# A change to a kernel

A Trainium2 kernel in raw Bass. Each change is traced through the code before it is run; then its result is given, and at the end why.

## The inputs

The reference program's inputs, by name, type and shape:

~~~text
x: float32 [8, 256, 128]
ctx_1024: float32 [8, 1601, 128]
L0_xattn_Wq: float32 [128, 1024]
L0_xattn_Wk: float32 [128, 1024]
L0_xattn_Wv: float32 [128, 1024]
L0_xattn_Wo: float32 [1024, 128]
L0_ffn_gate_weight: float32 [8, 128]
L0_ffn_W1: float32 [8, 128, 512]
L0_ffn_b1: float32 [8, 512]
L0_ffn_W2: float32 [8, 512, 128]
L0_ffn_b2: float32 [8, 128]
L0_ffn_Ws1: float32 [128, 512]
L0_ffn_bs1: float32 [512]
L0_ffn_Ws2: float32 [512, 128]
L0_ffn_bs2: float32 [128]
L1_xattn_Wq: float32 [128, 128]
L1_xattn_bq: float32 [128]
L1_xattn_Wk: float32 [128, 128]
L1_xattn_bk: float32 [128]
L1_xattn_Wv: float32 [128, 128]
L1_xattn_bv: float32 [128]
L1_xattn_Wr: float32 [128, 128]
L1_xattn_br: float32 [128]
L1_ffn_base_W: float32 [128, 128]
L1_ffn_base_b: float32 [128]
L1_ffn_shared_A: float32 [16, 128]
L1_ffn_shared_B: float32 [128, 16]
L1_ffn_routed_A: float32 [6, 16, 128]
L1_ffn_routed_B: float32 [6, 128, 16]
L1_ffn_router_W: float32 [6, 128]
L1_ffn_router_b: float32 [6]
~~~

## The kernel

This version passes the check below. Parts that the changes do not touch are left out, as marked.

~~~python
import concourse.bass as bass
from concourse import mybir
from contextlib import ExitStack
import math
F32 = mybir.dt.float32
F32R = mybir.dt.float32r
BF16 = mybir.dt.bfloat16
U32 = mybir.dt.uint32
ACT = mybir.ActivationFunctionType
ALU = mybir.AluOpType
AX = mybir.AxisListType
P = 128
B, S, D = 8, 256, 128
N = 1601
H, HD = 16, 64
NC = -(-N // P)
# ... lines 17 to 20 left out
def at(it, per, first):
    return first if it is None else it * per + first
# ... lines 23 to 37 left out
def attention_0(nc, x, ctx_in, wq, wk, wv, wo, XS, ident):
    G8 = H // 2
    STEPS = 2 * NC
    SLOTS = 4 * STEPS
    STAGES = 2 * B
    PIECES = [(0, 402), (402, 400), (802, 400), (1202, 400)]
# ... lines 44 to 55 left out
    def prep_slots(group):
        early = []
        if group == 0:
            early += [("cT", i) for i in range(3)] + [("cxT", 3)] + [("mask", i) for i in range(4)]
        early += [("q", i) for i in range(4)]
        vs = [("v", c) for c in range(NC)]
        for u in range(UNITS * 4):
            early.append(("max", u))
            if u in V_AFTER:
                early.append(vs.pop(0))
        slots = [[] for _ in range(SLOTS)]
        for n, item in enumerate(early):
            slots[n * MAX_END // len(early)].append(item)
        for i in range(2):
            slots[SHIFTS[i]].append(("shift", i))
        for i in range(2):
            slots[DIAG[i]].append(("diag", i))
        for i in range(4):
            slots[SPREAD[i]].append(("spread", i))
        assert len(vs) == len(LATE_V)
        for n, item in zip(LATE_V, vs):
            slots[n].append(item)
        return slots
    PREP = [sum(map(len, prep_slots(g))) - 4 for g in range(2)]
    def first_use(c):
        n = PREP[0]
        for s in range(c):
            n += (TAIL if s else 0) + (PREP[(s + 1) % 2] if s + 1 < STAGES else 0)
# ... lines 84 to 86 left out
    def numbered(slots, use):
        out = []
        for slot in slots:
            row = []
            for kind, i in slot:
                takes = kind not in ("recip", "shift", "diag")
                row.append((kind, i, use if takes else None))
                use += takes
            out.append(row)
        return out
    def plan(c, tail, prep):
        slots = [[] for _ in range(SLOTS)]
        if tail:
            slots[3].append(("den", 0))
            slots[7].append(("den", 1))
            for i in range(8):
                slots[RECIP[i]].append(("recip", i))
            slots[PROJ].append(("proj", 0))
        if prep:
            slots = [a + b for a, b in zip(slots, prep_slots((c + 1) % 2))]
        return numbered(slots, first_use(c))
    with ExitStack() as es:
# ... lines 109 to 113 left out
        cT = [[sb(f"cT_{part}{i}", [P, NC * P], F32R) for part in ("hi", "lo")] for i in range(2)]
# ... lines 115 to 117 left out
        shift = sb("shift", [P, G8 * S])
        probs = sb("probs", [P, 4, 4 * S])
        den = sb("den", [P, G8 * S])
# ... lines 121 to 168 left out
        def filled(eng, it, use):
            eng.wait_ge(bank_full[use % BANKS], at(it, PER_TURN // BANKS, use // BANKS + 1))
        def taken(eng, it, use):
            eng.wait_ge(bank_free[use % BANKS], at(it, PER_TURN // BANKS, use // BANKS + 1))
        def stages(eng, body):
            body(None, 0)
            with eng.Fori(0, 3) as it:
                for c in range(1, 5):
                    body(it, c)
            for c in range(13, STAGES):
                body(None, c)
# ... lines 180 to 185 left out
        def flags(it, c):
            return c > 0 or it is not None, it is not None or c + 1 < STAGES
        def use_of(slots, kind, index):
            return [use for slot in slots for k, i, use in slot if (k, i) == (kind, index)][0]
        def the_plan(it, c):
            return plan(c, *flags(it, c))
        def prologue_items():
            return [item for slot in numbered(prep_slots(0), 0) for item in slot]
        def prep_use(it, c, kind, index):
            return use_of([prologue_items()] if c < 0 else the_plan(it, c), kind, index)
# ... lines 196 to 198 left out
        def _(sp):
# ... lines 200 to 214 left out
            def body(it, c):
                if c % 2 == 0 and (it is not None or c < STAGES - 2):
                    transposed, scanned = at(it, 26, c // 2 * 13 + 4), at(it, 4, c // 2 * 2 + 1)
                    sp.wait_ge(hi_done, transposed)
                    sp.nop(nofuse=True)
                    sp.wait_ge(col_done, scanned)
                    load_context(at(it, 2, c // 2 + 1))
                    if c > 0:
                        taken(sp, it, use_of(the_plan(it, c), "proj", 0))
                    load_residual(at(it, 2, c // 2 + 1), (c // 2 + 1) % 2)
            stages(sp, body)
        @block.gpsimd
        def _(pool):
# ... lines 228 to 238 left out
            def body(it, c):
                for j in range(2, STEPS):
                    half = den[:, (j % 2) * 4 * S:(j % 2 + 1) * 4 * S]
                    if j < 4:
                        so_far = probs[:, buffer(c, j - 2), :]
                        if c > 0:
                            filled(pool, it, use_of(the_plan(it, c), "den", j - 2))
                    else:
                        so_far = half
                        pool.wait_ge(den_added, at(it, 4 * (STEPS - 2), c * (STEPS - 2) + j - 3))
                    pool.wait_ge(probs_done, steps_of(it, c, j + 1))
                    nc.gpsimd.tensor_tensor(half, so_far, probs[:, buffer(c, j), :], ALU.add).then_inc(den_added, 1)
                    if c > 0 and j == NORM_STEP:
                        normalise(it, c)
            stages(pool, body)
            normalise(None, STAGES)
        @block.tensor
        def _(pe):
# ... lines 257 to 278 left out
            def item(it, c, kind, i, use):
                bank, s = use % BANKS, c + 1
                if use >= BANKS:
                    taken(pe, it, use - BANKS)
                out = X[:, bank, :]
                if kind in ("cT", "cxT"):
# ... lines 285 to 291 left out
                elif kind == "mask":
                    pe.wait_ge(flag_done, at(it, 8, s // 2 * 4 + i + 1))
                    off, w = PIECES[i]
                    last = nc.tensor.matmul(out[:, :w], ones_b[:, :], c_flag[:, off:off + w], start=True, stop=True)
                elif kind == "q":
# ... lines 297 to 300 left out
                elif kind == "v":
                    last = split_product(out, cT[s // 2 % 2], Wv, slice(i * P, (i + 1) * P),
                                         slice(s % 2 * G8 * HD, (s % 2 + 1) * G8 * HD))
                elif kind == "max":
                    off, w = PIECES[i % 4]
                    last = nc.tensor.matmul(out[:, :w], Q[s % 2][0][:, i // 4 * P:(i // 4 + 1) * P],
                                            cT[s // 2 % 2][0][:, off:off + w], start=True, stop=True)
                elif kind == "spread":
# ... lines 309 to 313 left out
                elif kind == "den":
                    pe.wait_ge(den_added, at(it, 4 * (STEPS - 2), c * (STEPS - 2) - 1 + i))
                    for k in range(2):
                        for odd in range(2):
                            h = 4 * i + 2 * k + odd
                            last = nc.tensor.matmul(out[HD * odd:HD * odd + HD, k * S:(k + 1) * S], ones[:, :],
                                                    den[:, h * S:(h + 1) * S], start=True, stop=True)
                elif kind == "proj":
# ... lines 322 to 328 left out
            def qk(it, c, j, pair):
# ... lines 330 to 332 left out
                split_product(Sc[:, pair, :], cT[c // 2 % 2], Q[c % 2],
                              slice(j // 2 * P, (j // 2 + 1) * P), slice(first * S, (first + 2) * S))\
                    .then_inc(scores_done, 1)
            def pv(it, c, j, pair):
                if pair == 0:
# ... lines 338 to 340 left out
                    if j == 2 * (NC - BANKS):
                        for use in range(first_use(c) - BANKS, first_use(c)):
                            taken(pe, it, use)
# ... lines 344 to 352 left out
            def body(it, c):
                tail, prep = flags(it, c)
                slots = the_plan(it, c)
                for j in range(STEPS):
                    for part in range(4):
                        if part == 1:
                            pv(it, c, j, 0)
                            pv(it, c, j, 1)
                        elif part > 1 and j + 2 < STEPS:
                            qk(it, c, j + 2, part - 2)
                        elif part > 1 and prep:
                            qk(it, c + 1, j + 2 - STEPS, part - 2)
                        for kind, i, use in slots[4 * j + part]:
                            if use is not None:
                                item(it, c, kind, i, use)
            for kind, i, use in prologue_items():
                if use is not None:
                    item(None, -1, kind, i, use)
# ... lines 371 to 373 left out
            stages(pe, body)
            for n, kind in enumerate(("den", "den", "proj")):
                item(None, STAGES, kind, n % 2, first_use(STAGES) + n)
        @block.scalar
        def _(act):
# ... lines 379 to 387 left out
            def item(it, c, kind, i, use):
                bank, s = None if use is None else use % BANKS, c + 1
                if kind == "diag":
                    act.wait_ge(shift_steps, at(it, 20, 5 * s + 2))
                    for u in range(4 * i, 4 * i + 4):
                        nc.scalar.activation(shift_diag[:, u, :], ident[:, :], ACT.Copy,
                                             scale=neg_max[:, s % 2, u:u + 1]).then_inc(diag_done, 1)
                if kind not in ("cT", "cxT", "q", "v", "spread", "den"):
                    return
                if kind == "den" and (c > 1 or it is not None):
                    act.wait_ge(norm_done, at(it, 4, c - 1))
                filled(act, it, use)
                if kind in ("cT", "cxT"):
                    w = min(4, NC - 4 * i) * P
                    nc.scalar.activation(cT[s // 2 % 2][0][:, i * 512:i * 512 + w], X[:, bank, :w], ACT.Copy)\
                      .then_inc(hi_done, 1)
                    if kind == "cxT":
                        nc.scalar.activation(xnT[0][:, :], X[:, bank, w:w + S], ACT.Copy).then_inc(hi_done, 1)
                elif kind == "q":
                    nc.scalar.activation(Q[s % 2][0][:, i * 512:(i + 1) * 512], X[:, bank, :], ACT.Copy)\
                      .then_inc(hi_done, 1)
                elif kind == "v":
                    nc.scalar.activation(V[:, s % 2, i, :], X[:, bank, :], ACT.Copy).then_inc(bank_free[bank], 1)
                elif kind == "spread":
                    if c >= 0:
                        act.wait_ge(shifted, shifts_of(it, c, STEPS - 2 + i // 2, i % 2 + 1))
                    nc.scalar.activation(shift[:, i * 512:(i + 1) * 512], X[:, bank, :], ACT.Copy)\
                      .then_inc(bank_free[bank], 1)
                elif kind == "den":
                    nc.scalar.activation(rden[:, i * 512:(i + 1) * 512], X[:, bank, :], ACT.Copy)\
                      .then_inc(bank_free[bank], 1)
# ... lines 419 to 428 left out
            def body(it, c):
                tail, prep = flags(it, c)
                slots = the_plan(it, c)
                for j in range(STEPS):
                    if tail and j == 0:
                        copy_outT(it, c, 0)
                        copy_outT(it, c, 1)
                    if j + 1 < STEPS:
                        exp(it, c, j + 1)
                    elif prep:
                        exp(it, c + 1, 0)
                    for slot in slots[4 * j:4 * j + 4]:
                        for kind, i, use in slot:
                            item(it, c, kind, i, use)
            for kind, i, use in prologue_items():
                item(None, -1, kind, i, use)
            exp(None, 0, 0)
            stages(act, body)
            copy_outT(None, STAGES, 0)
            copy_outT(None, STAGES, 1)
            for i in range(2):
                item(None, STAGES, "den", i, first_use(STAGES) + i)
        @block.vector
        def _(dve):
# ... lines 453 to 483 left out
            def item(it, c, kind, i, use):
                s = c + 1
                b, pb = s // 2, s // 2 % 2
                bank = None if use is None else use % BANKS
                if kind in ("cT", "cxT"):
# ... lines 489 to 499 left out
                    last = low_part(it, cT[pb][1][:, cols], cT[pb][0][:, cols],
# ... lines 501 to 504 left out
                    nc.vector.tensor_scalar(c_flag[:, cols], f32(cT[pb][0][:, cols]), 0.0, None, ALU.not_equal)\
                      .then_inc(flag_done, 1)
                elif kind == "mask":
                    off, w = PIECES[i]
                    filled(dve, it, use)
                    nc.vector.tensor_scalar(mask_row[:, off:off + w], X[:, bank, :w], 0.0, MASKED,
                                            ALU.is_equal, ALU.mult).then_inc(bank_free[bank], 1)
                elif kind == "q":
# ... lines 513 to 515 left out
                elif kind == "max":
                    off, w = PIECES[i % 4]
                    filled(dve, it, use)
                    dve.nop(nofuse=True)
                    nc.vector.tensor_tensor_reduce(out=X[:, bank, :w], in0=X[:, bank, :w],
                                                   in1=mask_row[:, off:off + w], scale=1.0, scalar=-3e38,
                                                   op0=ALU.add, op1=ALU.max, accum_out=maxes[:, s % 2, i:i + 1])\
                      .then_inc(bank_free[bank], 1)
                elif kind == "shift":
                    half = UNITS // 2
                    units = slice(i * half, (i + 1) * half)
                    uses = [prep_use(it, c, "max", m) for m in range(4 * half * i, 4 * half * (i + 1))]
                    for use in [max(u for u in uses if u % BANKS == k) for k in range(BANKS)]:
                        taken(dve, it, use)
# ... lines 530 to 542 left out
                elif kind == "recip":
                    if i % 4 == 0:
                        taken(dve, it, use_of(the_plan(it, c), "den", i // 4))
                    part = rden[:, i * P:(i + 1) * P]
                    nc.vector.reciprocal(part, part).then_inc(recip_done, 1)
                elif kind == "proj":
# ... lines 549 to 554 left out
                    else:
                        taken(dve, it, use_of(the_plan(it, c - 1), "proj", 0))
                        out = XS[:, bass.ds(at(it, 4, 2 * ((c - 1) // 2)), 2), :]
                    nc.vector.tensor_tensor(out, acc[:, pb, :, :], psum, ALU.add).then_inc(bank_free[bank], 1)
            def subtract(it, c, j, pair):
                dve.wait_ge(scores_done, shifts_of(it, c, j, pair + 1))
                if pair == 0:
                    if j < 2:
                        for quarter in (2 * j, 2 * j + 1):
                            taken(dve, it, prep_use(it, c - 1, "spread", quarter))
# ... lines 565 to 569 left out
                nc.vector.tensor_tensor(probs[:, buffer(c, j), pair * 2 * S:(pair + 1) * 2 * S],
                                        Sc[:, pair, :],
                                        shift[:, first:first + 2 * S], ALU.add).then_inc(shifted, 1)
            def body(it, c):
                tail, prep = flags(it, c)
                slots = the_plan(it, c)
                for n in range(SLOTS):
                    j, part = n // 4, n % 4
                    if part >= 2:
                        if j + 2 < STEPS:
                            subtract(it, c, j + 2, part - 2)
                        elif prep:
                            subtract(it, c + 1, j + 2 - STEPS, part - 2)
                    for kind, i, use in slots[n]:
                        item(it, c, kind, i, use)
            for kind, i, use in prologue_items():
                item(None, -1, kind, i, use)
# ... lines 587 to 589 left out
            stages(dve, body)
            last = first_use(STAGES)
            taken(dve, None, last)
            taken(dve, None, last + 1)
# ... lines 594 to 596 left out
            item(None, STAGES, "proj", 0, last + 2)
def moe_0(nc, gate_w, w1, b1, w2, b2, ws1, bs1, ws2, bs2, XS, ident):
# ... lines 599 to 608 left out
    with ExitStack() as es:
# ... lines 610 to 640 left out
        before = sb("before", [P, P], BF16)
# ... lines 642 to 671 left out
        def experts(eng, body):
            body(None, 0)
            body(None, 1)
            with eng.Fori(0, E // 2 - 1) as it:
# ... lines 676 to 681 left out
        def _(sp):
# ... lines 683 to 701 left out
            def body(it, c):
                sp.wait_ge(w_split, at(it, 8, 4 * c))
                e = at(it, 2, c)
                load_weights(c + 1, w1[e, :, :], w2[e, :, :])
                if it is not None or c > 1:
                    sp.wait_ge(y_taken, at(it, 2 * TG, c * TG))
                load_gate(c + 1, e)
            body(None, 1)
            with sp.Fori(0, E // 2 - 1) as it:
# ... lines 711 to 713 left out
        def _(pool):
# ... lines 715 to 724 left out
            def split(it, c):
                pool.wait_ge(w_loaded[c % 2], at(it, 32, 32 * (c // 2 + 1)))
                if it is not None or c >= 2:
                    pool.wait_ge(down_done, step_of(it, c - 1, 0))
                for n, (raw, W) in enumerate(((w1_raw, W1), (w2_raw, W2))):
# ... lines 730 to 734 left out
            def body(it, c):
                if c < E:
                    split(it, c + 1)
                for tg in range(TG):
                    if c > 0:
                        cols = acc[:, tg * 512:(tg + 1) * 512]
                        pool.wait_ge(y_taken, at(it, 2 * TG, c * TG + tg + 1))
                        if c > 1:
                            pool.wait_ge(added, at(it, 2 * TG, (c - 2) * TG + tg + 1))
                        nc.gpsimd.tensor_tensor(cols, cols, gated[:, tg % 2, :], ALU.add).then_inc(added, 1)
# ... lines 745 to 747 left out
        def _(pe):
# ... lines 749 to 764 left out
            def up(it, c, k):
# ... lines 766 to 768 left out
                if it is not None or c * STEPS + k >= 4:
# ... lines 770 to 775 left out
            def down(it, c, k):
                tg, fc = k // FC, k % FC
                pe.wait_ge(lo_done, step_of(it, c, k + 1))
                if fc == 0 and (it is not None or c * TG + tg >= 2):
# ... lines 780 to 785 left out
            def body(it, c):
                for k in range(STEPS):
                    up(it, c, k)
                    if k >= LAG:
                        down(it, c, k - LAG)
                    elif c > 0:
                        down(it, c - 1, STEPS + k - LAG)
                    if c == 0:
                        if k < ROUNDS:
                            pe.wait_ge(counted, 3 * (k + 1))
                            nc.tensor.matmul(R[:, 1, 0:3], ones_b[:, :], above[:, :], start=True, stop=True)\
                              .then_inc(summed, 1)
                        else:
                            pe.wait_ge(ties_ready, 2)
                            nc.tensor.matmul(R[:, 0, 0:1], ones_b[:, :], n_greater[:, :], start=True, stop=True)
                            nc.tensor.matmul(R[:, 0, P:2 * P], ones_b[:, :], equal[:, :], start=True, stop=True)
                            nc.tensor.matmul(R[:, 0, 2 * P:3 * P], before[:, :], equal[:, :], start=True,
                                             stop=True).then_inc(ties_summed, 1)
                            pe.wait_ge(gate_ready, 1)
                            nc.tensor.transpose(R[:, 1, P:2 * P], gate[:, :], ident[:, :]).then_inc(gateT_filled, 1)
# ... lines 806 to 816 left out
        def _(act):
# ... lines 818 to 825 left out
            def body(it, c):
                for k in range(STEPS):
                    act.wait_ge(up_done, step_of(it, c, k + 1))
                    if it is not None or c * STEPS + k >= 4:
                        act.wait_ge(lo_done, step_of(it, c, k - 3))
                    col = at(it, 2 * FC, c * FC + k % FC)
                    act.nop(nofuse=True)
                    nc.scalar.activation(h[:, k % 4, :], U[:, k % 4, :], ACT.Gelu_apprx_tanh,
                                         bias=smallT[:, bass.ds(col, 1)]).then_inc(gelu_done, 1)
            experts(act, body)
        @block.vector
        def _(dve):
# ... lines 838 to 902 left out
            def cut(it, c, k):
                dve.wait_ge(gelu_done, step_of(it, c, k + 1))
                if it is not None or c * STEPS + k >= 4:
# ... lines 906 to 924 left out
            def body(it, c):
                for k in range(STEPS):
                    if c == 0:
                        if k > 0 and k <= ROUNDS:
                            narrow(k - 1)
                        if k < ROUNDS:
                            count()
                        else:
                            tie_counts()
                            select()
                    cut(it, c, k)
                    if k % FC == FC - 1:
                        if k >= FC:
                            take_y(it, c, k // FC - 1)
                        elif c > 0:
                            take_y(it, c - 1, TG - 1)
# ... lines 941 to 943 left out
                dve.wait_ge(accT_filled, g + 1)
                rows = XS[:, 4 * g:4 * g + 4, :]
                nc.vector.tensor_tensor(rows, rows, U[:, g, :].rearrange("p (t d) -> p t d", d=D), ALU.add)\
                  .then_inc(accT_added, 1)
def attention_1(nc, ctx_in, wq, bq, wk, bk, wv, bv, wr, br, XS, ident):
    STEPS = (NC + 1) // 2
    SLOTS = 2 * STEPS
    STAGES = B
# ... lines 952 to 980 stand in the diff
        def sb(name, shape, dt=F32):
            return es.enter_context(nc.sbuf_tensor("b_" + name, shape, dt))
        def sem(name):
            return es.enter_context(nc.semaphore("b_" + name))
        xn = sb("xn", [P, TILES, D])
        squares = sb("squares", [P, TILES, D])
        stats = sb("stats", [P, 2, TILES])
        xT = [sb("xT_hi", [P, B * S], F32R), sb("xT_lo", [P, B * S], F32R)]
# ... lines 989 to 999 left out
        cT = [sb("cT_hi", [P, NC * P], F32R), sb("cT_lo", [P, NC * P], F32R)]
# ... lines 1001 to 1009 left out
        den = sb("den", [P, 2 * S])
# ... lines 1011 to 1030 left out
        shift_steps = sem("shift_steps")
        scores_done, probs_done, pv_done = sem("scores_done"), sem("probs_done"), sem("pv_done")
        den_added, norm_done = sem("den_added"), sem("norm_done")
        block = es.enter_context(nc.Block())
        TURN = first_use(3) - first_use(1)
        assert TURN % 2 == 0
        def filled(eng, it, use):
            eng.wait_ge(bank_full[use % 2], at(it, TURN // 2, use // 2 + 1))
        def taken(eng, it, use):
# ... lines 1040 to 1051 stand in the diff
            return at(it, 2 * STEPS, c * STEPS + first)
        def before_in_buffer(it, c, j):
            if j >= 4:
                return step_of(it, c, j - 3)
            return step_of(it, c - 1, (j + 4 if j < 3 else 3) + 1)
        def rows_of(j, k):
            return LAST if 2 * j + k == NC - 1 else P
        def chunks_of(j):
            return min(2, NC - 2 * j)
        @block.sync
        def _(sp):
            for i, w in enumerate((wq, wk, wr, wv)):
                sp.dma_start(w_raw[:, i, :], w).then_inc(w_loaded, 16)
            for i, b in enumerate((bq, bk, br)):
                sp.dma_start(b_rows[i:i + 1, :], b.rearrange("(a d) -> a d", a=1)).then_inc(w_loaded, 16)
            sp.dma_start(bv_row[:, :], bv.rearrange("(a d) -> a d", a=1)).then_inc(w_loaded, 16)
            sp.wait_ge(consts, 1)
            def load(dst, b, loaded):
                sp.dma_start(dst[:, 0:NC - 1, :],
                             ctx_in[b, 0:(NC - 1) * P, :].rearrange("(c p) d -> p c d", p=P)).then_inc(loaded, 16)
                sp.dma_start(dst[0:LAST, NC - 1, :], ctx_in[b, (NC - 1) * P:N, :]).then_inc(loaded, 16)
            def load_for_transposes(it, s):
                sp.wait_ge(c_hi_done, at(it, 8, 4 * s))
                load(c_in[:, :, :], at(it, 2, s), c_in_loaded)
            load(c_in[:, :, :], 0, c_in_loaded)
# ... lines 1077 to 1087 stand in the diff
            nc.gpsimd.memset(ones[:, :], 1.0).then_inc(consts, 1)
            nc.gpsimd.memset(ones_b[:, :], 1.0).then_inc(consts, 1)
            def body(it, c):
                for j in range(1, STEPS - 1):
                    pool.wait_ge(probs_done, step_of(it, c, j + 1))
                    if j == 1:
                        if c > 0:
                            filled(pool, it, [u for s in the_plan(it, c) for k, i, u in s if k == "den"][0])
                        first = probs[:, 0, :]
                    else:
                        pool.wait_ge(den_added, at(it, 2 * (STEPS - 2), c * (STEPS - 2) + j - 1))
                        first = den[:, :]
                    nc.gpsimd.tensor_tensor(den[:, :], first, probs[:, j % 4, :], ALU.add).then_inc(den_added, 1)
            stages(pool, body)
        @block.tensor
        def _(pe):
# ... lines 1104 to 1116 left out
            def split_product(out, a, b, cols_a, cols_b, stop=True):
                nc.tensor.matmul(out, a[0][:, cols_a], b[0][:, cols_b], start=True, stop=False)
                nc.tensor.matmul(out, a[0][:, cols_a], b[1][:, cols_b], start=False, stop=False)
                return nc.tensor.matmul(out, a[1][:, cols_a], b[0][:, cols_b], start=False, stop=stop)
            for g in range(4):
                pe.wait_ge(xT_done, g + 1)
                if g >= 2:
                    pe.wait_ge(q_done, g - 1)
                split_product(PV[:, g % 2, :], Wq, xT, slice(0, D), slice(g * 512, (g + 1) * 512)).then_inc(q_filled, 1)
# ... lines 1126 to 1132 stand in the diff
                if kind == "cT":
                    pe.wait_ge(c_in_loaded, at(it, 64, 32 * (s + 1)))
                    for ch in range(4 * i, min(4 * i + 4, NC)):
                        last = nc.tensor.transpose(out[:, ch % 4 * P:(ch % 4 + 1) * P], c_in[:, ch, :],
                                                   ident[:, :])
                elif kind == "angle":
                    off, w = PIECES[i]
                    last = split_product(out[:, :w], Wkr, cT, slice(0, D), slice(off, off + w))
                elif kind == "max":
                    off, w = PIECES[i % 4]
# ... lines 1143 to 1146 left out
                    last = nc.tensor.matmul(out[:, :w], Qs[s % 2][0][:, i // 4 * P:(i // 4 + 1) * P],
                                            K[s % 2][0][:, off:off + w], start=True, stop=True)
                elif kind == "den":
                    pe.wait_ge(den_added, at(it, 2 * (STEPS - 2), c * (STEPS - 2)))
                    for k in range(2):
                        nc.tensor.matmul(out[:, 0:S], ones[:, :], den[:, k * S:(k + 1) * S], start=(k == 0), stop=False)
                    last = nc.tensor.matmul(out[:, 0:S], ones[0:LAST, :], probs[0:LAST, (STEPS - 1) % 4, 0:S],
                                            start=False, stop=True)
                elif kind == "proj":
# ... lines 1156 to 1177 left out
            def pv(it, c, j, k):
# ... lines 1179 to 1181 left out
                        pe.wait_ge(c_loaded[c % 2], at(it, 32, 32 * (c // 2 + 1)))
                        if c > 1:
                            pe.wait_ge(norm_done, at(it, 2, c - 1))
                if k >= chunks_of(j):
                    return
                rows = rows_of(j, k)
                last = nc.tensor.matmul(PV[:, c % 2, 0:S], c_nat[0:rows, c % 2, 2 * j + k, :],
                                        probs[0:rows, j % 4, k * S:(k + 1) * S],
                                        start=(j == 0 and k == 0), stop=(j == STEPS - 1))
# ... lines 1191 to 1212 stand in the diff
            stages(pe, body)
            for n, kind in enumerate(("den", "proj")):
                item(None, STAGES, kind, 0, first_use(STAGES) + n)
        @block.scalar
        def _(act):
            act.wait_ge(var_ready, 1)
            nc.scalar.activation(stats[:, 1, :], stats[:, 1, :], ACT.Sqrt).then_inc(std_ready, 1)
            for g in range(4):
                act.wait_ge(xT_filled, g + 1)
                nc.scalar.activation(xT[0][:, g * 512:(g + 1) * 512], Sc[:, g, :], ACT.Copy).then_inc(xT_hi_done, 1)
            act.wait_ge(wT_done, 2)
            for g in range(4):
                act.wait_ge(q_filled, g + 1)
# ... lines 1226 to 1244 stand in the diff
            def exp(it, c, j):
                act.wait_ge(scores_done, step_of(it, c, j + 1))
                if c > 0 or j > 3:
                    act.wait_ge(pv_done, before_in_buffer(it, c, j))
                if j >= 4:
                    act.wait_ge(den_added, at(it, 2 * (STEPS - 2), c * (STEPS - 2) + (j - 4 or 1)))
                elif c > 0 and j == 2:
                    filled(act, it, [u for s in the_plan(it, c) for k, i, u in s if k == "den"][0])
                elif c > 0:
                    act.wait_ge(den_added, at(it, 2 * (STEPS - 2), (c - 1) * (STEPS - 2) + (j + 4 if j < 2 else j)))
                rows, cols = rows_of(j, 0) if chunks_of(j) == 1 else P, chunks_of(j) * S
# ... lines 1256 to 1273 stand in the diff
        def _(dve):
            chain = [0]
            def link(ins):
                chain[0] += 1
                ins.then_inc(dve_chain, 1)
                dve.wait_ge(dve_chain, chain[0])
            dve.wait_ge(wT_filled, 1)
            nc.vector.tensor_copy(wkT[:, :], X[:, 0, 0:D]).then_inc(wT_done, 1)
            nc.vector.tensor_copy(b_cols[:, :], X[:, 0, D:D + 3]).then_inc(wT_done, 1)
# ... lines 1283 to 1294 left out
                dve.wait_ge(xT_hi_done, g + 1)
                nc.vector.tensor_tensor(xT[1][:, cols], Sc[:, g, :], f32(xT[0][:, cols]), ALU.subtract).then_inc(xT_done, 1)
            dve.wait_ge(q_done, 4)
            dve.wait_ge(w_ready, 5)
            def take_q(it, s):
                rows = Qf[:, bass.ds(at(it, 2 * S, s * S), S)]
                nc.vector.tensor_copy(Qs[s % 2][0][:, :], rows).then_inc(qs_ready, 1)
                dve.wait_ge(qs_ready, at(it, 4, 2 * s + 1))
# ... lines 1303 to 1318 stand in the diff
                    if s > 0:
                        dve.wait_ge(cos_done, at(it, 8, 4 * s + i - 3))
                    t, n = turns[:, i, :w], whole[:, i, :w]
                    done = at(it, 24, 12 * s + 3 * i + 1), at(it, 24, 12 * s + 3 * i + 2)
                    nc.vector.tensor_scalar(t, X[:, bank, :w], 1.0 / (2.0 * math.pi), turn[:, 1:2], ALU.mult, ALU.add)\
                      .then_inc(bank_free[bank], 1)
                    taken(dve, it, use)
                    nc.vector.tensor_scalar(n, t, ROUND, ROUND, ALU.add, ALU.subtract).then_inc(angle_steps, 1)
# ... lines 1327 to 1330 left out
                elif kind == "max":
                    if i < 4:
                        off, w = PIECES[i]
                        dve.wait_ge(k_hi_done, at(it, 8, 4 * s + i + 1))
                        nc.vector.tensor_tensor(K[s % 2][1][:, off:off + w], cosT[:, i, :w],
                                                f32(K[s % 2][0][:, off:off + w]), ALU.subtract).then_inc(k_lo_done, 1)
                    filled(dve, it, use)
                    w = min(PIECES[i % 4][1], N - PIECES[i % 4][0])
# ... lines 1339 to 1346 stand in the diff
                    nc.vector.tensor_tensor(shift_diag[:, s % 2, :, :],
                                            ident[:, :].unsqueeze(1).to_broadcast([P, 2, P]),
                                            bc(neg_max[:, s % 2, :], P), ALU.mult).then_inc(shift_steps, 1)
                elif kind == "den":
                    filled(dve, it, use)
                    nc.vector.reciprocal(rden[:, :], X[:, bank, 0:S]).then_inc(bank_free[bank], 1)
                    taken(dve, it, use)
                elif kind == "norm":
                    dve.wait_ge(pv_done, step_of(it, c, 0))
                    nc.vector.tensor_tensor(outT[:, :], PV[:, (c - 1) % 2, 0:S], rden[:, :], ALU.mult)\
                      .then_inc(norm_done, 1)
                elif kind == "proj":
                    filled(dve, it, use)
# ... lines 1360 to 1377 stand in the diff
def ffn_1(nc, base_w, base_b, shared_a, shared_b, routed_a, routed_b, router_w, router_b, XS, ident, out):
    E, RK = routed_a.shape[0], routed_a.shape[1]
    ER = E * RK
    T = B * S
    ROWS = E + ER
    with ExitStack() as es:
        def sb(name, shape, dt=F32):
            return es.enter_context(nc.sbuf_tensor("f_" + name, shape, dt))
# ... lines 1386 to 1423 left out
        def _(sp):
# ... lines 1425 to 1438 left out
        def _(pool):
# ... lines 1440 to 1450 left out
        def _(pe):
# ... lines 1452 to 1498 left out
        def _(act):
# ... lines 1500 to 1513 left out
        def _(dve):
# ... lines 1515 to 1579 left out
def kernel(**inputs):
# ... lines 1581 to 1586 left out
    for name in _INS:
        a = _np.ascontiguousarray(inputs[name])
        arrays[f"in_{name}_dram"] = a
        args.append(nc.dram_tensor(f"in_{name}_dram", a.shape, _mybir.dt.from_np(a.dtype), kind="ExternalInput").ap())
    for i, (shape, dtype) in enumerate(_OUTS):
        dt = _mybir.dt.from_np(_np.dtype(dtype))
        args.append(nc.dram_tensor(f"out_{i}_dram", shape, dt, kind="ExternalOutput").ap())
# ... lines 1594 to 1600 left out
~~~

## The check

Each version is built for the chip and then run in the instruction-level simulator with its race detector on. The run must end, and the outputs must be finite and agree with the reference within bounds. A version can fail by a data race, a semaphore race, a deadlock, NaN or inf, wrong values, a read of memory that it has not written, or a refusal by the build. The simulator fills memory that was never written with NaN and refuses most reads of bytes that still belong to an earlier tile.

## Change 1, to the kernel above

~~~diff
--- before.py
+++ after.py
@@ -952,29 +952,43 @@
     PIECES = [(0, 402), (402, 400), (802, 400), (1202, 400)]
     TWO_PI = 6.2831850
     ROUND = float(3 << 22)
-    PREP_USES, TAIL_USES = 16, 2
+    def prep_of(c, kind):
+        return c + 2 if kind in ("cT", "angle") else c + 1
+    def uses_of(c):
+        return 2 * (c > 0) + 8 * (c + 1 < STAGES) + 8 * (c + 2 < STAGES)
+    def numbered(items, use):
+        out = []
+        for c, kind, i in items:
+            takes = kind in ("cT", "angle", "max", "den", "proj")
+            out.append((c, kind, i, use if takes else None))
+            use += takes
+        return out
+    PROLOGUE = numbered([(-2, kind, i) for kind in ("cT", "angle") for i in range(4)] +
+                        [(-1, kind, i) for kind in ("cos", "k_hi") for i in range(4)] +
+                        [(-1, "max", i) for i in range(8)] + [(-1, "shift", 0)] +
+                        [(-1, kind, i) for kind in ("cT", "angle") for i in range(4)], 0)
     def first_use(c):
-        return PREP_USES * (1 + min(c, STAGES - 1)) + TAIL_USES * max(c - 1, 0)
-    def plan(c, tail, prep):
+        return 24 + sum(map(uses_of, range(c)))
+    COS, K_HI, MAX, SHIFT = [0, 0, 0, 0], [2, 3, 4, 5], [3, 4, 5, 6, 7, 7, 8, 8], 9
+    TRANSPOSE, ANGLE = [6, 7, 8, 9], [10, 11, 12, 13]
+    def plan(c, tail, maxima, angles):
         slots = [[] for _ in range(SLOTS)]
-        if prep:
-            for i in range(4):
-                slots[i].append(("cT", i))
-                slots[i + 2].append(("angle", i))
-            for i in range(8):
-                slots[6 + i // 2].append(("max", i))
-            slots[9].append(("shift", 0))
         if tail:
             slots[1].append(("den", 0))
             slots[1].append(("norm", 0))
             slots[5].append(("proj", 0))
+        if maxima:
+            for kind, where in (("cos", COS), ("k_hi", K_HI), ("max", MAX), ("shift", [SHIFT])):
+                for i, slot in enumerate(where):
+                    slots[slot].append((kind, i))
+        if angles:
+            for kind, where in (("cT", TRANSPOSE), ("angle", ANGLE)):
+                for i, slot in enumerate(where):
+                    slots[slot].append((kind, i))
         use, out = first_use(c), []
         for slot in slots:
-            row = []
-            for kind, i in slot:
-                takes = kind not in ("norm", "shift")
-                row.append((kind, i, use if takes else None))
-                use += takes
+            row = [(kind, i, use) for _, kind, i, use in numbered([(c, kind, i) for kind, i in slot], use)]
+            use += sum(u is not None for _, _, u in row)
             out.append(row)
         return out
     with ExitStack() as es:
@@ -1040,12 +1054,13 @@
             eng.wait_ge(bank_free[use % 2], at(it, TURN // 2, use // 2 + 1))
         def stages(eng, body):
             body(None, 0)
-            with eng.Fori(0, 3) as it:
+            with eng.Fori(0, 2) as it:
                 for c in (1, 2):
                     body(it, c)
-            body(None, STAGES - 1)
+            for c in range(5, STAGES):
+                body(None, c)
         def flags(it, c):
-            return c > 0, it is not None or c + 1 < STAGES
+            return c > 0, it is not None or c + 1 < STAGES, it is not None or c + 2 < STAGES
         def the_plan(it, c):
             return plan(c, *flags(it, c))
         def step_of(it, c, first):
@@ -1077,11 +1092,14 @@
             load(c_nat[:, 0, :, :], 0, c_loaded[0])
             load_for_transposes(None, 1)
             load(c_nat[:, 1, :, :], 1, c_loaded[1])
-            with sp.Fori(0, 3) as it:
-                for c in (1, 2):
-                    load_for_transposes(it, c + 1)
+            def body(it, c):
+                tail, maxima, angles = flags(it, c)
+                if angles:
+                    load_for_transposes(it, c + 2)
+                if c > 0 and maxima:
                     sp.wait_ge(pv_done, step_of(it, c, 0))
                     load(c_nat[:, (c + 1) % 2, :, :], at(it, 2, c + 1), c_loaded[(c + 1) % 2])
+            stages(sp, body)
         @block.gpsimd
         def _(pool):
             nc.gpsimd.memset(c_in[:, NC - 1, :], 0.0).then_inc(consts, 1)
@@ -1126,7 +1144,7 @@
             pe.wait_ge(w_ready, 5)
             pe.wait_ge(q_done, 4)
             def item(it, c, kind, i, use):
-                bank, s = use % 2, c + 1
+                bank, s = use % 2, prep_of(c, kind)
                 if use >= 2:
                     taken(pe, it, use - 2)
                 out = X[:, bank, :]
@@ -1191,22 +1209,22 @@
                 if k == chunks_of(j) - 1:
                     last.then_inc(pv_done, 1)
             def body(it, c):
-                tail, prep = flags(it, c)
+                tail, maxima, angles = flags(it, c)
                 slots = the_plan(it, c)
                 for j in range(STEPS):
                     for k in range(2):
                         pv(it, c, j, k)
                         if j + 2 < STEPS:
                             qk(it, c, j + 2, k)
-                        elif prep:
+                        elif maxima:
                             qk(it, c + 1, j + 2 - STEPS, k)
                         for kind, i, use in slots[2 * j + k]:
                             if use is not None:
                                 item(it, c, kind, i, use)
             pe.wait_ge(consts, 3)
-            for use, (kind, i) in enumerate([("cT", i) for i in range(4)] + [("angle", i) for i in range(4)] +
-                                            [("max", i) for i in range(8)]):
-                item(None, -1, kind, i, use)
+            for c, kind, i, use in PROLOGUE:
+                if use is not None:
+                    item(None, c, kind, i, use)
             for j in range(2):
                 for k in range(2):
                     qk(None, 0, j, k)
@@ -1226,19 +1244,21 @@
                 nc.scalar.activation(Qf[:, g * 512:(g + 1) * 512], PV[:, g % 2, :], ACT.Identity, bias=b_cols[:, 0:1])\
                   .then_inc(q_done, 1)
             def item(it, c, kind, i, use):
-                s = c + 1
+                s = prep_of(c, kind)
                 if kind == "cT":
                     filled(act, it, use)
                     w = min(4, NC - 4 * i) * P
                     nc.scalar.activation(cT[0][:, i * 512:i * 512 + w], X[:, use % 2, :w], ACT.Copy)\
                       .then_inc(c_hi_done, 1)
-                elif kind == "angle":
-                    off, w = PIECES[i]
+                elif kind == "cos":
+                    w = PIECES[i][1]
                     act.wait_ge(angle_steps, at(it, 24, 12 * s + 3 * i + 3))
                     if s > 0:
                         act.wait_ge(k_lo_done, at(it, 8, 4 * s + i - 3))
                     nc.scalar.activation(cosT[:, i, :w], turns[:, i, :w], ACT.Sin, scale=TWO_PI)\
                       .then_inc(cos_done, 1)
+                elif kind == "k_hi":
+                    off, w = PIECES[i]
                     act.wait_ge(cos_done, at(it, 8, 4 * s + i + 1))
                     nc.scalar.activation(K[s % 2][0][:, off:off + w], cosT[:, i, :w], ACT.Copy)\
                       .then_inc(k_hi_done, 1)
@@ -1256,18 +1276,18 @@
                 nc.scalar.activation(probs[0:rows, j % 4, 0:cols], Sc[0:rows, j % 4, 0:cols], ACT.Exp)\
                   .then_inc(probs_done, 1)
             def body(it, c):
-                tail, prep = flags(it, c)
+                tail, maxima, angles = flags(it, c)
                 slots = the_plan(it, c)
                 for j in range(STEPS):
                     if j + 1 < STEPS:
                         exp(it, c, j + 1)
-                    elif prep:
+                    elif maxima:
                         exp(it, c + 1, 0)
                     for slot in slots[2 * j:2 * j + 2]:
                         for kind, i, use in slot:
                             item(it, c, kind, i, use)
-            for use, (kind, i) in enumerate([("cT", i) for i in range(4)] + [("angle", i) for i in range(4)]):
-                item(None, -1, kind, i, use)
+            for c, kind, i, use in PROLOGUE:
+                item(None, c, kind, i, use)
             exp(None, 0, 0)
             stages(act, body)
         @block.vector
@@ -1303,16 +1323,16 @@
                 nc.vector.tensor_tensor(Qs[s % 2][1][:, :], rows, f32(Qs[s % 2][0][:, :]), ALU.subtract)\
                   .then_inc(qs_ready, 1)
             def item(it, c, kind, i, use):
-                s = c + 1
+                s = prep_of(c, kind)
                 bank = None if use is None else use % 2
-                if kind == "cT":
+                if kind == "cos" and i == 0:
+                    take_q(it, s)
+                elif kind == "cT":
                     w = min(4, NC - 4 * i) * P
                     cols = slice(i * 512, i * 512 + w)
                     dve.wait_ge(c_hi_done, at(it, 8, 4 * s + i + 1))
                     nc.vector.tensor_tensor(cT[1][:, cols], X[:, bank, :w], f32(cT[0][:, cols]), ALU.subtract)\
                       .then_inc(bank_free[bank], 1)
-                    if i == 3:
-                        take_q(it, s)
                 elif kind == "angle":
                     off, w = PIECES[i]
                     filled(dve, it, use)
@@ -1339,8 +1359,9 @@
                     nc.vector.tensor_reduce(maxes[:, s % 2, i:i + 1], X[:, bank, :w], AX.X, ALU.max)\
                       .then_inc(bank_free[bank], 1)
                 elif kind == "shift":
-                    taken(dve, it, last_max_use(c) - 1)
-                    taken(dve, it, last_max_use(c))
+                    uses = max_uses(it, c)
+                    for bank in range(2):
+                        taken(dve, it, max(u for u in uses if u % 2 == bank))
                     nc.vector.tensor_reduce(neg_max[:, s % 2, :], maxes[:, s % 2, :].rearrange("p (u k) -> p u k", k=4),
                                             AX.X, ALU.max, negate=True).then_inc(shift_steps, 1)
                     dve.wait_ge(shift_steps, at(it, 4, 2 * s + 1))
@@ -1360,18 +1381,15 @@
                     rows = XS[:, bass.ds(at(it, 4, 2 * (c - 1)), 2), :]
                     nc.vector.tensor_tensor(rows, rows, X[:, bank, :2 * D].rearrange("p (j d) -> p j d", d=D), ALU.add)\
                       .then_inc(bank_free[bank], 1)
-            def last_max_use(c):
-                if c < 0:
-                    return PREP_USES - 1
-                return max(u for slot in plan(c, c > 0, True) for k, i, u in slot if k == "max")
+            def max_uses(it, c):
+                items = PROLOGUE if c < 0 else [(c, *item) for slot in the_plan(it, c) for item in slot]
+                return [use for _, kind, _, use in items if kind == "max"]
             def body(it, c):
                 for slot in the_plan(it, c):
                     for kind, i, use in slot:
                         item(it, c, kind, i, use)
-            for use, (kind, i) in enumerate([("cT", i) for i in range(4)] + [("angle", i) for i in range(4)] +
-                                            [("max", i) for i in range(8)]):
-                item(None, -1, kind, i, use)
-            item(None, -1, "shift", 0, None)
+            for c, kind, i, use in PROLOGUE:
+                item(None, c, kind, i, use)
             stages(dve, body)
             for n, (kind, use) in enumerate((("den", first_use(STAGES)), ("norm", None), ("proj", first_use(STAGES) + 1))):
                 item(None, STAGES, kind, 0, use)
~~~

### Trace

1. The diff, hunk by hunk.
 - Plan: new `prep_of`, `uses_of`, `numbered`, `PROLOGUE` and slot lists. `cT` and `angle` now run for context c+2; `cos`, `k_hi`, `max` and `shift` for c+1.
 - `stages`: two loop turns instead of three, then stages 5 to 7. `flags` returns three values.
 - SP: loads of `c_in` and `c_nat` move into a staged body.
 - PE: `s` comes from `prep_of`; the prologue comes from `PROLOGUE`.
 - ACT: the former `angle` item splits into `cos` (reads `turns`, writes `cosT`) and `k_hi` (writes `K`).
 - DVE: `take_q` moves to `cos` 0; the `shift` waits come from `max_uses`.

2. Counts. NC = 13, STEPS = 7, SLOTS = 14, STAGES = 8. `uses_of`: stage 0 gives 16, stages 1 to 5 give 18, stage 6 gives 10 (no angles) and stage 7 gives 2. `first_use` is 24, 40, 58, 76, 94, 112, 130, 140, 142. The prologue takes 8 + 8 + 8 = 24, matching the start. `TURN` = 76 − 40 = 36, which is even. The loop covers stages 1 to 4; at it=1, c=2 the uses are 94 to 111, and stage 5 starts at 112. In the loop all three flags are true, right up to stage 4 (4+2 < 8). The comprehension in `plan` passes the outer `use` in its first iterable, so it sees the running value.

3. Order of uses in a middle stage, with f = `first_use(c)`: den f, max0 f+1, max1 f+2, proj f+3, max2 f+4, max3 f+5, cT0 f+6, max4 f+7, max5 f+8, cT1 f+9, max6 f+10, max7 f+11, cT2 f+12, cT3 f+13, angles f+14 to f+17. PE, ACT and DVE all walk the same plan, so the numbers agree. PE's `taken(pe, it, use - 2)` follows that order, and DVE frees the banks in that order.

4. Does `angle` on PE read `cT` before it is written? The printed branch has no wait of its own. angle0 is f+14 and waits for f+12, cT2's `bank_free`. DVE reached that after cT0 and cT1 in its FIFO, each after `c_hi_done`. Angle0 needs columns 0 to 401 and angle1 402 to 801, chunks 0 and 1. Angle1 waits for cT3, before angles 2 and 3 need chunks 2 and 3. In the prologue, use 4 waits for use 2, and uses 20 and 21 wait for 18 and 19. Closed by `taken(pe, it, use - 2)`.

5. `cT` has one buffer: can the new context overwrite one still read? ACT's cT0 for c+2 in stage c waits for PE's transpose. That transpose follows angle3 of stage c−1 in PE order, and the Trainium skill's TensorE page states that matmuls start and complete in program order. DVE's low part waits for ACT. In the prologue, cT for context 1 likewise follows angle3 of context 0. Closed.

6. `turns` now lives across a stage boundary. In stage c the angle for s = c+2 waits `cos_done` ≥ 4s+i−3 = 4(c+1)+i+1, which is exactly cos i of context c+1, issued by ACT at slot 0. Cos for c+1 waits `angle_steps` ≥ 12s+3i+3, produced in stage c−1 slots 10 to 13, or in the prologue for s = 0 and 1. For s=1 the prologue's second angles wait `cos_done` 1 to 4 from the prologue's first cos items. Values and trips match: 12 steps and 4 cos per context, and 24 and 8 per turn.

7. `cosT`. Cos for s waits `k_lo_done` ≥ 4s+i−3, the low part of item i for s−1. That low part waited for the `k_hi` which reads the same piece, so both readers are done. `k_hi` waits `cos_done` 4s+i+1, so the ACT read after write is guarded.

8. `K[s % 2]` is written earlier than before by DVE (slots 3 to 6). The last reader of that parity is qk(c−1, 6), issued at j=4 of stage c−1. ACT's `k_hi` at slot 2 follows exp(c, 1) and exp(c, 2), whose `scores_done` waits come from later PE matmuls. DVE's low part waits `k_hi_done`. Closed by in-order matmul completion.

9. `take_q` moves ahead of den, so its old protection must be replaced. It writes `Qs[(c+1) % 2]`, last read by qk(c−1, 6). DVE's previous item is angle3 of stage c−1 with `filled(dve, it, use)`; PE issues that angle at slot 13, after qk(c−1, 6) at j=4. At c=6, stage 5 still has angles (5+2 < 8); at c=7 there is no cos. At c=0 it writes `Qs[1]` for the first time. `qs_ready` 2s+1 matches two increments per context. Cos 1 to 3 and `k_hi` match no printed DVE branch and do nothing.

10. Deadlock check. Max0 at PE slot 3 (where lines 1143–1146, left out, may hold its waits) can need `k_hi` 0 at ACT slot 2. ACT is past exp(c, 2), whose scores come from qk at PE j=0 and whose den wait is met at PE slot 1. Max2 at slot 5 can need `k_hi` 2 after exp(c, 3), whose scores come from qk at j=1. Max3 at slot 6 can need `k_hi` 3, also after exp(c, 3). cT0 and cT1 on ACT follow exp(c, 4), with scores from PE j=2 and pv of step 0. Max5 waits for cT0 freed and max6 for max5 freed, none needing later PE work. cT2 and cT3 follow exp(c, 5), whose scores come from j=3. PE's angle0 therefore gets its bank. ACT's cos at slot 0 waits for DVE angle3 of the previous stage, which needs only PE slot 13 and `cos_done` already posted. No cycle appears.

11. Shift: `max_uses` gives f+1, f+2, f+4, f+5, f+7, f+8, f+10 and f+11, both parities. The last uses f+10 and f+11 are waited; in the prologue, 14 and 15. DVE issues shift at slot 9, after max7 at slot 8, and before PE's qk(c+1, 0) at slot 10. Reassigning `bank` there harms nothing later in that branch.

12. SP. `c_in` gets contexts 0 and 1 in the prologue, and 2 to 7 in stages 0 to 5. Each waits `c_hi_done` 4(c+2), i.e. every earlier context's transposes evacuated. PE waits `c_in_loaded` 32(s+1), or 64 per turn: two loads of 32. Only one load can be in flight, so no early increments fill the count. `c_nat` gets contexts 2 to 7 in stages 1 to 6, after `pv_done` ≥ 7c, so the prior user of that parity has finished. PE's wait `32 * (c // 2 + 1)` matches. SP's first wait in stage 1 needs 12, from stage 0; PE needs context 2's `c_nat` only in stage 2. The prologue wait of 4, then 8, is met by ACT's two `cT` runs.

13. Last trips. Stage 6 has maxima and no angles, 10 uses, 130 to 139; stage 7 has den 140 and proj 141; the final den and proj use 142 and 143. Exp(c+1, 0), qk and pv follow `maxima`, so no engine runs a step another omits. No operand changes engine or memory type, and no tile grows.

14. Forecast. The riskiest new access is the early `Qs` write in `take_q`, closed by `filled(dve, it, use)` of the previous stage's angle3 and in-order matmuls. Next is `turns` across stages, closed by `cos_done` and `angle_steps`. What remains is unseen text such as lines 1143–1146 and 1156–1177. The printed lines point to a pass.

Verdict before the run: it passes the check (chance of passing: 86 in 100).

### Result

The version passed the check.

## Why change 1 passed

A near version deadlocked:

~~~text
DeadlockException: Deadlock detected!
simulate(): machine quiescent with 5 timeline(s) still parked — deadlock:
  Core 0: DVE waits for an instruction of its own.
  The program has branches, so an instruction said to be still to come may never run.
  Core 0: DVE is stuck at I-17625 (EventSemaphore, just before kernel.py:1364): b_bank0_free (Sem198) is 70 and must be >= 71. DVE I-17630 (Reciprocal, kernel.py:1372) would add 1, but comes 3 instructions after this wait, on the same engine; 1 more instruction would add to it.
[cut]
~~~

From that version to this one:

~~~diff
--- before.py
+++ after.py
@@ -1360,6 +1360,7 @@
                       .then_inc(bank_free[bank], 1)
                 elif kind == "shift":
-                    taken(dve, it, last_max_use(c) - 1)
-                    taken(dve, it, last_max_use(c))
+                    uses = max_uses(it, c)
+                    for bank in range(2):
+                        taken(dve, it, max(u for u in uses if u % 2 == bank))
                     nc.vector.tensor_reduce(neg_max[:, s % 2, :], maxes[:, s % 2, :].rearrange("p (u k) -> p u k", k=4),
                                             AX.X, ALU.max, negate=True).then_inc(shift_steps, 1)
@@ -1381,8 +1382,7 @@
                     nc.vector.tensor_tensor(rows, rows, X[:, bank, :2 * D].rearrange("p (j d) -> p j d", d=D), ALU.add)\
                       .then_inc(bank_free[bank], 1)
-            def last_max_use(c):
-                if c < 0:
-                    return max(u for c, k, i, u in PROLOGUE if k == "max")
-                return max(u for slot in plan(c, c > 0, True, True) for k, i, u in slot if k == "max")
+            def max_uses(it, c):
+                items = PROLOGUE if c < 0 else [(c, *item) for slot in the_plan(it, c) for item in slot]
+                return [use for _, kind, _, use in items if kind == "max"]
             def body(it, c):
                 for slot in the_plan(it, c):
~~~

The weak point is the `shift` item in stage 6, the only stage with `maxima` but no `angles`. From `first_use(6)` = 130, its uses are den 130, max0 131, max1 132, proj 133 and max2 to max7 at 134 to 139. The passing version takes the numbers from `the_plan(it, c)`, so it waits for 138 and 139, both freed by earlier DVE reductions.

The near version's helper called `plan(c, c > 0, True, True)`. That inserts cT0 and cT1 among the maxima and puts max7 at 141, so the waits were for 140 and 141. Use 140 is stage 7's den in bank 0. Its threshold is 140 // 2 + 1 = 71, while the even uses 0 to 138 supply 70. The message gives exactly this: `b_bank0_free` is 70 and must be >= 71, and the `Reciprocal` that would add 1 comes later on DVE.

The rule comes from the code and the message: an in-order engine cannot wait for its own later increment. In the earlier kernel `plan(c, c > 0, True)` was safe because `cT`, `angle` and `max` shared one flag, so every stage with a shift had exactly that plan.

On a chip. No chip run of this version is shown, and a pass in the simulator leaves that open.

The trace in hindsight. The forecast was right. Step 13 comes nearest to deciding it: its recount of stage 6 as 130 to 139 is correct, but it was never carried to `shift`. Step 11 is false where it says "The last uses f+10 and f+11 are waited" without limit. In stages 0 and 6 the last maxima are f+8 and f+9: 32 and 33, and 138 and 139. Stage 6 is where the near version deadlocked. Step 11's list of the maxima's uses, f+1 to f+11, likewise holds only in stages 1 to 5. Step 13 is wrong that `pv` follows `maxima`: PE calls `pv(it, c, j, k)` in every stage, and of the three only `exp` and `qk` for context c+1 hang on that flag; the slip did no harm. No other false number was found in the recount.

The result settles, for the simulator, the doubt in steps 10 and 14 about left-out lines 1143–1146 and 1156–1177. Step 10's deadlock argument leaned on unseen waits there.

To carry over. When one scheduling flag is split in two, check every helper that rebuilds the plan with fixed flags against the edge stages where the flags differ, and recount the uses it waits for there.
